# A change to a kernel

A Trainium2 kernel in Tile. Each change is traced through the code before it is run; then its result is given, and at the end why.

## The inputs

The reference program's inputs, by name, type and shape:

~~~text
x: float32 [2, 128, 512]
ctx_1024: float32 [2, 2048, 512]
mask_BxS2_bk0: bool [2, 2048]
L0_xattn_g1: float32 [512]
L0_xattn_b1: float32 [512]
L0_xattn_g2: float32 [512]
L0_xattn_b2: float32 [512]
L0_xattn_Wq: float32 [512, 1024]
L0_xattn_Wkv: float32 [512, 2048]
L0_xattn_Wout: float32 [1024, 512]
L0_attn_qw: float32 [512, 512]
L0_attn_kw: float32 [512, 512]
L0_attn_vw: float32 [512, 512]
L0_attn_ow: float32 [512, 512]
L0_ffn_Wg: float32 [512, 2048]
L0_ffn_bg: float32 [2048]
L0_ffn_Wu: float32 [512, 2048]
L0_ffn_bu: float32 [2048]
L0_ffn_Wd: float32 [2048, 512]
L0_ffn_bd: float32 [512]
L0_ffn_Wq: float32 [512, 512]
L0_ffn_keys: float32 [4, 64, 2, 64]
L0_ffn_down_embed: float32 [2048, 512]
L0_ffn_up_embed: float32 [2048, 512]
~~~

## The kernel

This version passes the check below.

~~~python
from contextlib import ExitStack
import numpy as np
import concourse.bacc as bacc
import concourse.bass as bass
import concourse.tile as tile
from concourse import mybir
from concourse.bass import ds
from concourse.bass_utils import run_bass_kernel_spmd
F32 = mybir.dt.float32
F32R = mybir.dt.float32r
F16 = mybir.dt.float16
I32 = mybir.dt.int32
U32 = mybir.dt.uint32
U8 = mybir.dt.uint8
AF = mybir.ActivationFunctionType
ALU = mybir.AluOpType
AX = mybir.AxisListType
PSUM = bass.MemoryType.PSUM
P = 128
D = 512
KD = 4
NSLOT = 384
BIG = 1.0e30
EPS = 1e-5
WSCALE = 1024.0
C_X = 0
C_WO = 12
C_ATT = 16
C_PQ = 24
C_GU = 26
C_WD = 42
C_DN = 50
C_UP = 58
NCHUNK = 66
K_ID, K_TRI, K_IOTA, K_IC, K_IS, K_SG = 0, 128, 256, 640, 672, 675
K_BASE, K_ISB, K_P32, K_EB, K_GM = 676, 677, 679, 680, 681
K_CM, K_C, K_S, K_EH, K_END = 696, 824, 856, 872, 1384
def build(tc, x, ctx, mask, w, col, bdrow, keys, cst, out):
    with ExitStack() as es:
        _build(es, tc, x, ctx, mask, w, col, bdrow, keys, cst, out)
def _build(es, tc, x, ctx, mask, w, col, bdrow, keys, cst, out):
    nc = tc.nc
    V, S, G, T, SY = nc.vector, nc.scalar, nc.gpsimd, nc.tensor, nc.sync
    cp = es.enter_context(tc.tile_pool(name="cp", bufs=1))
    sm = es.enter_context(tc.tile_pool(name="sm", bufs=2))
    rawp = es.enter_context(tc.tile_pool(name="rawp", bufs=4))
    ring1 = es.enter_context(tc.tile_pool(name="ring1", bufs=9))
    xe = ExitStack()
    xa = xe.enter_context(tc.tile_pool(name="xa", bufs=1))
    pj = xe.enter_context(tc.tile_pool(name="pj", bufs=3, space=PSUM))
    sc = xe.enter_context(tc.tile_pool(name="sc", bufs=2, space=PSUM))
    pt = xe.enter_context(tc.tile_pool(name="pt", bufs=2, space=PSUM))
    pv = xe.enter_context(tc.tile_pool(name="pv", bufs=1, space=PSUM))
    xs = cp.tile([P, 2, D], F32, name="xs")
    for b in range(2):
        SY.dma_start(xs[:, b, :], x[b])
    mki = xa.tile([P, 8], I32, name="mki")
    S.dma_start(mki[:], mask)
    mk8 = mki[:].bitcast(U8)
    cs = cp.tile([P, K_END], F32, name="cs")
    S.dma_start(cs[:, :K_CM], cst[:, :K_CM])
    colt = cp.tile([P, 48], F32, name="colt")
    S.dma_start(colt[:], col)
    ident = cs[:, K_ID:K_ID + P]
    iota = cs[:, K_IOTA:K_IOTA + NSLOT]
    neghalf = cp.tile([P, 4], F32, name="neghalf")
    G.memset(neghalf[:], -0.5)
    ones = xa.tile([P, P], F32, name="ones")
    G.memset(ones[:], 1.0)
    warm = cp.tile([P, 1], F32, name="warm")
    S.activation(warm[:], neghalf[:, 0:1], AF.Exp)
    raws, parts = {}, {}
    rings = [ring1]
    limit = [0]
    def fetch(i):
        if i not in raws and i not in parts and i < NCHUNK:
            r = rawp.tile([P, 1024], F32, tag="raw", name=f"raw{i}")
            SY.dma_start(r[:], w[i])
            raws[i] = r
    def split(dst_h, dst_l, src, he=None, le=None):
        if he == "g":
            G.tensor_copy(dst_h, src)
        else:
            S.activation(dst_h, src, AF.Copy)
        (G if le == "g" else V).tensor_tensor(dst_l, src, dst_h.bitcast(F32), ALU.subtract)
    order = [c for g in range(4) for c in (C_X + 3 * g, C_X + 3 * g + 1, C_X + 3 * g + 2)]
    for g in range(4):
        order.insert(min(3 * g + 5, len(order)) + g, C_WO + g)
    order += list(range(C_ATT, C_GU))
    for j in range(8):
        order += [C_GU + 2 * j, C_GU + 2 * j + 1] + ([C_WD + j - 1] if j else [])
    order += [C_DN, C_WD + 7]
    for j in range(1, 8):
        order += [C_DN + j, C_UP + j - 1]
    order.append(C_UP + 7)
    at = {c: n for n, c in enumerate(order)}
    limit[0] = at[C_PQ - 1]
    def chunk(i, look=2):
        for c in order[at[i]:at[i] + look + 1]:
            if c in parts or at[c] > limit[0]:
                continue
            for f in order[at[c]:at[c] + 2]:
                fetch(f)
            r = raws.pop(c)
            ring = rings[-1] if c >= C_PQ and at[c] % 5 == 0 else ring1
            h = ring.tile([P, 1024], F32R, tag="wh", name=f"wh{c}")
            l = ring.tile([P, 1024], F32R, tag="wl", name=f"wl{c}")
            with tc.high_priority(offset=-LATER * (at[c] - at[i])):
                S.activation(h[:], r[:], AF.Copy)
                for n in range(2):
                    v = slice(512 * n, 512 * n + 512)
                    (G if c in POOL_CHUNKS else V).tensor_tensor(l[:, v], r[:, v], h[:, v].bitcast(F32), ALU.subtract)
            parts[c] = (h, l)
        return parts[i]
    def view(i, k):
        h, l = chunk(i)
        return [t[:].rearrange("p (k n) -> p k n", k=k) for t in (h, l)]
    cols256 = lambda i: view(i, 4)
    rows256 = lambda i: view(i, 2)
    def mm3(o, lh, ll, rh, rl, first, last):
        T.matmul(o, lhsT=lh, rhs=rh, start=first, stop=False)
        T.matmul(o, lhsT=lh, rhs=rl, start=False, stop=False)
        T.matmul(o, lhsT=ll, rhs=rh, start=False, stop=last)
    def ln_rows(dsts, srcs, mul=1.0, add=EPS):
        n = len(srcs)
        mv = sm.tile([P, n, 2], F32, tag="mv", name="mv")
        for i, s in enumerate(srcs):
            st = sm.tile([P, 6], F32, tag="st", name="st")
            V.bn_stats(st[:], s)
            V.bn_aggr(mv[:, i, :], st[:])
        rs = sm.tile([P, n], F32, tag="rs", name="rs")
        V.tensor_scalar(rs[:], mv[:, :, 1], mul, add, ALU.mult, ALU.add)
        G.tensor_tensor(rs[:], rs[:], neghalf[:, :n], ALU.pow)
        for i, (d, s) in enumerate(zip(dsts, srcs)):
            V.tensor_scalar(d, s, mv[:, i, 0:1], rs[:, i:i + 1], ALU.subtract, ALU.mult)
    LN2 = dict(mul=1.0 + EPS, add=EPS * EPS)
    fetch(0)
    cnt = xa.tile([P, 1], F32, name="cnt")
    V.tensor_reduce(cnt[:], mk8, AX.X, ALU.add)
    tot = xa.tile([P, 2], F32, name="tot")
    V.tensor_scalar(tot[:], cs[:, K_ISB:K_ISB + 2], cnt[:], None, ALU.mult)
    po = pv.tile([P, 512], F32, tag="pv", name="po")
    T.matmul(po[:, 0:1], lhsT=cs[:, K_TRI:K_TRI + P], rhs=cnt[:], start=True, stop=True)
    T.matmul(po[:, 2:4], lhsT=ones[:], rhs=tot[:], start=True, stop=True)
    off = xa.tile([P, 4], F32, name="off")
    V.tensor_copy(off[:, 0:1], po[:, 0:1])
    V.tensor_copy(off[:, 2:4], po[:, 2:4])
    ov = cp.tile([P, 4], F32, name="ov")
    V.tensor_scalar(ov[:, 0:2], off[:, 2:4], 256.5, None, ALU.is_gt)
    V.tensor_tensor(ov[:, 2:3], off[:, 2:3], off[:, 3:4], ALU.add)
    V.scalar_tensor_tensor(out=ov[:, 2:3], in0=ov[:, 2:3], scalar=NSLOT + 0.5, in1=ov[:, 0:1], op0=ALU.is_gt, op1=ALU.max)
    V.tensor_tensor(ov[:, 0:1], ov[:, 2:3], ov[:, 1:2], ALU.max)
    ovi = cp.tile([P, 1], I32, name="ovi")
    V.tensor_copy(ovi[:], ov[:, 0:1])
    V.tensor_scalar(ov[:, 3:4], ov[:, 0:1], -1.0, 1.0, ALU.mult, ALU.add)
    nofl = ov[:, 3:4]
    vov = nc.values_load(ovi[0:1, 0:1], min_val=0, max_val=1,
                         skip_runtime_bounds_check_because="computed as 0 or 1 above")
    with tc.If(vov > 0):
        with tc.tile_pool(name="fb", bufs=1) as fb:
            general_path(tc, fb, (pj, sc, pt, pv), xs, ctx, mask, w, cs, colt, neghalf, LN2)
    lth = xa.tile([P, KD, 256], F32R, name="lth")
    ltl = xa.tile([P, KD, 256], F32R, name="ltl")
    def transpose_affine(rows, n, gcol, bcol, hi, lo):
        for k in range(KD):
            p = pt.tile([P, 512], F32, tag="pt", name="pt")
            for i in range(n):
                T.transpose(p[:, P * i:P * i + P], rows(i)[:, P * k:P * k + P], ident)
            y = sm.tile([P, 384], F32, tag="y", name="y")
            S.activation(y[:, :P * n], p[:, :P * n], AF.Identity, bias=colt[:, bcol + k:bcol + k + 1],
                         scale=colt[:, gcol + k:gcol + k + 1])
            split(hi[:, k, :], lo[:, k, :], y[:, :P * n])
    la = rawp.tile([P, 2, D], F32, tag="raw", name="la")
    for b in range(2):
        ln_rows([la[:, b, :]], [xs[:, b, :]], **LN2)
    transpose_affine(lambda i: la[:, i, :], 2, 8, 12, lth, ltl)
    mk = xa.tile([P, 32], F32, name="mk")
    V.tensor_copy(mk[:], mk8)
    ca = xa.tile([P, 48], F32, name="ca")
    cb = xa.tile([P, 48], F32, name="cb")
    G.memset(ca[:, 0:16], 0.0)
    G.memset(cb[:, 0:16], 0.0)
    V.tensor_copy(ca[:, 16:48], mk8)
    src, dst = ca, cb
    for d in (1, 2, 4, 8, 16):
        V.tensor_tensor(dst[:, 16:48], src[:, 16:48], src[:, 16 - d:48 - d], ALU.add)
        src, dst = dst, src
    Dm = xa.tile([P, 36], F32, name="Dm")
    V.tensor_tensor(Dm[:, 0:32], src[:, 16:48], mk[:], ALU.mult)
    sg = cs[:, K_SG:K_SG + 1]
    ed = xa.tile([P, 4], F32, name="ed")
    V.tensor_scalar(ed[:, 0:1], off[:, 0:1], sg, cs[:, K_BASE:K_BASE + 1], ALU.mult, ALU.add)
    V.scalar_tensor_tensor(out=ed[:, 1:2], in0=cnt[:], scalar=sg, in1=ed[:, 0:1], op0=ALU.mult, op1=ALU.add)
    V.tensor_tensor(ed[:, 2:3], ed[:, 0:1], ed[:, 1:2], ALU.min)
    V.tensor_tensor(ed[:, 3:4], ed[:, 0:1], ed[:, 1:2], ALU.max)
    G.tensor_copy(Dm[:, 32:33], sg)
    V.tensor_tensor(Dm[:, 33:34], cs[:, K_EB:K_EB + 1], off[:, 0:1], ALU.subtract)
    G.tensor_copy(Dm[:, 34:36], cs[:, K_P32:K_P32 + 2])
    A = xa.tile([P, NSLOT], F32, name="A")
    V.tensor_scalar(A[:], iota, ed[:, 2:3], None, ALU.is_ge)
    V.scalar_tensor_tensor(out=A[:], in0=iota, scalar=ed[:, 3:4], in1=A[:], op0=ALU.is_lt, op1=ALU.mult)
    pg = pv.tile([P, 3, 64], F32, tag="pv", name="pg")
    for j in range(3):
        T.matmul(pg[:, j, 0:36], lhsT=A[:, P * j:P * j + P], rhs=Dm[:], start=True, stop=True)
    gt = xa.tile([P, 3, 36], F32, name="gt")
    V.tensor_copy(gt[:], pg[:, :, 0:36])
    tg = xa.tile([P, 3], F32, name="tg")
    V.tensor_tensor(tg[:], gt[:, :, 32], cs[:, K_IS:K_IS + 3], ALU.mult)
    V.scalar_tensor_tensor(out=tg[:], in0=tg[:], scalar=-1.0, in1=gt[:, :, 33], op0=ALU.add, op1=ALU.add)
    eq = xa.tile([P, 3, 32], F32, name="eq")
    V.tensor_tensor(eq[:], gt[:, :, 0:32], tg[:].unsqueeze(2).to_broadcast((P, 3, 32)), ALU.is_equal)
    V.tensor_tensor(eq[:], eq[:], cs[:, K_IC:K_IC + 32].unsqueeze(1).to_broadcast((P, 3, 32)), ALU.mult)
    ci = xa.tile([P, 3], F32, name="ci")
    V.tensor_reduce(ci[:], eq[:], AX.X, ALU.add)
    V.tensor_tensor(ci[:], ci[:], gt[:, :, 34], ALU.add)
    ri = xa.tile([P, 3], U32, name="ri")
    V.tensor_scalar_min(ri[:], ci[:], 4095.0)
    cr = xa.tile([P, 3, D], F32, name="cr")
    for j in range(3):
        G.indirect_dma_start(
            out=cr[:, j, :], out_offset=None, in_=ctx,
            in_offset=bass.IndirectOffsetOnAxis(ap=ri[:, j:j + 1], axis=0),
        )
    bias = xa.tile([P, 2, NSLOT], F32, name="bias")
    G.memset(bias[:, 0, 0:P], 0.0)
    G.memset(bias[:, 1, 256:384], 0.0)
    V.tensor_scalar(bias[:, 0, P:384], iota[:, 0:256], off[:, 2:3], -BIG, ALU.is_ge, ALU.mult)
    n1 = xa.tile([P, 1], F32, name="n1")
    V.tensor_scalar(n1[:], off[:, 3:4], -1.0, float(NSLOT), ALU.mult, ALU.add)
    V.tensor_scalar(bias[:, 1, 0:256], iota[:, P:384], n1[:], -BIG, ALU.is_lt, ALU.mult)
    x1 = cp.tile([P, 2, D], F32, name="x1")
    xp = xe.enter_context(tc.tile_pool(name="xp", bufs=1))
    gp = xe.enter_context(tc.tile_pool(name="gp", bufs=2))
    hp = xe.enter_context(tc.tile_pool(name="hp", bufs=3))
    cth = xp.tile([P, KD, NSLOT], F32R, name="cth")
    ctl = xp.tile([P, KD, NSLOT], F32R, name="ctl")
    def wout(g, b, oh, ol):
        wo = rows256(C_WO + g)
        p = pj.tile([P, D], F32, tag="pj", name="px1")
        for i in range(2):
            mm3(p[:], oh[:, b, i, :], ol[:, b, i, :], wo[0][:, i, :], wo[1][:, i, :], i == 0, i == 1)
        V.scalar_tensor_tensor(out=x1[:, b, :], in0=p[:], scalar=nofl, in1=(x1 if g else xs)[:, b, :],
                               op0=ALU.mult, op1=ALU.add)
    def project(g):
        qh = gp.tile([P, 2, 256], F32R, tag="qh", name=f"qh{g}")
        ql = gp.tile([P, 2, 256], F32R, tag="ql", name=f"ql{g}")
        kh = gp.tile([P, 2, 640], F32R, tag="kh", name=f"kh{g}")
        kl = gp.tile([P, 2, 640], F32R, tag="kl", name=f"kl{g}")
        vt = gp.tile([P, 5, 256], F32, tag="vt", name=f"vt{g}")
        wq = cols256(C_X + 3 * g)
        pq = pj.tile([P, 2, 256], F32, tag="pj", name="pq")
        for m in range(2):
            for k in range(KD):
                mm3(pq[:, m, :], wq[0][:, k, P * m:P * m + P], wq[1][:, k, P * m:P * m + P],
                    lth[:, k, :], ltl[:, k, :], k == 0, k == KD - 1)
        split(qh[:], ql[:], pq[:])
        wk = cols256(C_X + 3 * g + 1)
        pk = pj.tile([P, 2, 256], F32, tag="pj", name="pk")
        for m in range(2):
            for k in range(KD):
                mm3(pk[:, m, :], wk[0][:, k, P * m:P * m + P], wk[1][:, k, P * m:P * m + P],
                    lth[:, k, :], ltl[:, k, :], k == 0, k == KD - 1)
        for m in range(2):
            lat = lambda t: t[:, m, :].rearrange("p (a n) -> p a n", n=P)[:, 0:5:4, :]
            split(lat(kh), lat(kl), pk[:, m, :].rearrange("p (a n) -> p a n", n=P))
        wv = cols256(C_X + 3 * g + 2)
        def values(tiles, xh, xl, cols):
            p = pj.tile([P, 2, 256], F32, tag="pj", name="pvv")
            for i, (t, c) in enumerate(zip(tiles, cols)):
                for k in range(KD):
                    mm3(p[:, i, :], xh[:, k, c:c + P], xl[:, k, c:c + P], wv[0][:, k, :], wv[1][:, k, :],
                        k == 0, k == KD - 1)
            n = len(tiles)
            step_ = tiles[-1] - tiles[0] if n > 1 else 1
            S.activation(vt[:, tiles[0]:tiles[-1] + 1:step_, :], p[:, :n, :], AF.Copy)
        values([0, 4], lth, ltl, [0, P])
        if g == 0:
            for j in range(3):
                ln_rows([cr[:, j, :]], [cr[:, j, :]])
            transpose_affine(lambda i: cr[:, i, :], 3, 0, 4, cth, ctl)
        for m in range(2):
            p = pj.tile([P, NSLOT], F32, tag="pj", name="pkc")
            for k in range(KD):
                mm3(p[:], wk[0][:, k, P * m:P * m + P], wk[1][:, k, P * m:P * m + P],
                    cth[:, k, :], ctl[:, k, :], k == 0, k == KD - 1)
            split(kh[:, m, P:512], kl[:, m, P:512], p[:])
        values([1, 2], cth, ctl, [0, P])
        values([3], cth, ctl, [256])
        return qh, ql, kh, kl, vt
    def attend(g, qh, ql, kh, kl, vt):
        po = pv.tile([P, 2, 2, P], F32, tag="pv", name="po")
        oh = gp.tile([P, 2, 2, P], F32R, tag="oh", name=f"oh{g}")
        ol = gp.tile([P, 2, 2, P], F32R, tag="ol", name=f"ol{g}")
        for b in range(2):
            for m in range(2):
                pts = []
                for a in range(2):
                    r = 64 * a
                    s = sc.tile([P, NSLOT], F32, tag="sc", name="s")
                    qs = slice(P * b, P * b + P)
                    ks = slice(256 * b, 256 * b + NSLOT)
                    mm3(s[:], qh[r:r + 64, m, qs], ql[r:r + 64, m, qs],
                        kh[r:r + 64, m, ks], kl[r:r + 64, m, ks], True, True)
                    tt = hp.tile([P, NSLOT], F32, tag="tt", name="tt")
                    nm = hp.tile([P, 2], F32, tag="nm", name="nm")
                    V.tensor_tensor_reduce(out=tt[:], in0=s[:], in1=bias[:, b, :], scale=-0.125, scalar=3.0e38,
                                           op0=ALU.add, op1=ALU.min, accum_out=nm[:, 0:1])
                    S.activation(tt[:], tt[:], AF.Exp, bias=nm[:, 0:1], scale=-1.0, accum_out=nm[:, 1:2])
                    V.reciprocal(nm[:, 1:2], nm[:, 1:2])
                    V.tensor_scalar(tt[:], tt[:], nm[:, 1:2], None, ALU.mult)
                    p = pt.tile([P, 3, P], F32, tag="pt", name="ptp")
                    for j in range(3):
                        T.transpose(p[:, j, :], tt[:, P * j:P * j + P], ident)
                    pp = hp.tile([P, 3, P], F32, tag=f"pp{a}", name="pp")
                    if a == 0:
                        S.activation(pp[:], p[:], AF.Copy)
                    else:
                        V.tensor_copy(pp[:], p[:])
                    pts.append(pp)
                for j in range(3):
                    for a in range(2):
                        T.matmul(po[64 * a:64 * a + 64, b, m, :],
                                 lhsT=vt[:, 2 * b + j, 128 * m + 64 * a:128 * m + 64 * a + 64],
                                 rhs=pts[a][:, j, :], start=j == 0, stop=j == 2)
            split(oh[:, b], ol[:, b], po[:, b])
            if g == 3:
                wout(g, b, oh, ol)
                prio.append(tc.cur_priority)
        return oh, ol
    prio = []
    pend = None
    for g in range(4):
        qkv = project(g)
        if pend is not None:
            for b in range(2):
                wout(g - 1, b, *pend)
        pend = attend(g, *qkv)
    SY.dma_start(cs[:, K_CM:K_END], cst[:, K_CM:K_END])
    xe.close()
    ring2 = es.enter_context(tc.tile_pool(name="ring2", bufs=2, side=RIGHT, reuse_waits="tile"))
    rings.append(ring2)
    limit[0] = at[C_PQ] + AHEAD
    fp = es.enter_context(tc.tile_pool(name="fp", bufs=1, side=RIGHT, reuse_waits="tile"))
    x2 = cp.tile([P, 2, D], F32, name="x2")
    fh = fp.tile([P, KD, 2, P], F32R, name="fh")
    fl = fp.tile([P, KD, 2, P], F32R, name="fl")
    bd = fp.tile([P, D], F32, name="bd")
    kb = fp.tile([P, 4, P], F32, name="kb")
    qt = fp.tile([P, 4, 2, P], F32, name="qt")
    io16 = fp.tile([P, P], F16, name="io16")
    G.tensor_copy(io16[:], iota[:, 0:P])
    gm16 = fp.tile([P, 4, 16], F16, name="gm16")
    G.tensor_copy(gm16[:], cs[:, K_GM:K_GM + 4].unsqueeze(2).to_broadcast((P, 4, 16)))
    i8 = cs[:, K_IC:K_IC + 8]
    ctab = cs[:, K_C:K_C + 32].unsqueeze(1).to_broadcast((P, 16, 32))
    stab = cs[:, K_S:K_S + 16].unsqueeze(1).to_broadcast((P, 16, 16))
    cmask = cs[:, K_CM:K_CM + P]
    rscale = 1.0 / float(np.sqrt(np.float32(32.0)))
    sels = []
    class Batch:
        def __init__(self, b, a1, a2, pb, pw):
            self.b, self.a1, self.a2, self.pb, self.pw = b, a1, a2, pb, pw
        def one(self, shape, dt, tag, name=None):
            return self.a1.tile(shape, dt, tag=f"{tag}{self.b}", name=name or tag)
        def two(self, shape, dt, tag):
            return self.a2.tile(shape, dt, tag=f"{tag}{self.b}", name=tag)
        def bank(self, name):
            return self.pw[self.b].tile([P, 4, P], F32, tag=f"w{self.b}", name=name)
        def norm_t(self, src, hi, lo):
            n = self.one([P, D], F32, "t2", "lnx")
            mv = sm.tile([P, 2], F32, tag=f"mv{self.b}", name="mv")
            st = sm.tile([P, 6], F32, tag=f"st{self.b}", name="st")
            rs = sm.tile([P, 1], F32, tag=f"rs{self.b}", name="rs")
            V.bn_stats(st[:], src)
            V.bn_aggr(mv[:], st[:])
            V.tensor_scalar_add(rs[:], mv[:, 1:2], EPS)
            G.tensor_tensor(rs[:], rs[:], neghalf[:, :1], ALU.pow)
            V.tensor_scalar(n[:], src, mv[:, 0:1], rs[:], ALU.subtract, ALU.mult)
            p = self.bank("plt")
            for k in range(KD):
                T.transpose(p[:, k, :], n[:, P * k:P * k + P], ident)
            split(hi, lo, p[:])
        def proj(self, i, xh, xl):
            p = self.bank("pqkv")
            o = p[:].rearrange("p c n -> p (c n)")
            for c in range(2):
                ww = rows256(C_ATT + 2 * i + c)
                for j in range(2):
                    k = 2 * c + j
                    mm3(o, xh[:, k, :], xl[:, k, :], ww[0][:, j, :], ww[1][:, j, :], k == 0, k == 3)
            return o
        def rope(self, o):
            t1 = self.one([P, 16, 32], F32, "t1")
            t2 = self.one([P, 16, 16, 2], F32, "t2")
            p3 = o.rearrange("p (h d) -> p h d", h=16)
            p4 = o.rearrange("p (h d two) -> p h d two", h=16, two=2)
            V.tensor_tensor(t1[:], p3, ctab, ALU.mult)
            V.scalar_tensor_tensor(out=t2[:, :, :, 0], in0=p4[:, :, :, 1], scalar=-1.0, in1=stab,
                                   op0=ALU.mult, op1=ALU.mult)
            V.tensor_tensor(t2[:, :, :, 1], p4[:, :, :, 0], stab, ALU.mult)
            V.tensor_tensor(t1[:], t1[:], t2[:].rearrange("p h d two -> p h (d two)"), ALU.add)
            return t1
        def heads_t(self, t1, i):
            pp = self.bank("pqt")
            for c in range(4):
                T.transpose(pp[:, c, :], t1[:, 4 * c:4 * c + 4, :].rearrange("p h d -> p (h d)"), ident)
            r = self.one([P, KD, P], F32, f"r{i}_")
            S.activation(r[:], pp[:], AF.Copy)
            return r
        def scores(self, j):
            s = self.bank("sa")
            r = 32 * j
            for c in range(4):
                T.matmul(s[:, c, :], lhsT=self.q[r:r + 32, c, :], rhs=self.k[r:r + 32, c, :],
                         start=True, stop=True, tile_position=(r, 0))
            tt = self.two([P, 4, P], F32, "ta")
            for c in range(4):
                h = 4 * j + c
                V.tensor_tensor_reduce(out=tt[:, c, :], in0=s[:, c, :], in1=cmask, scale=-rscale,
                                       scalar=3.0e38, op0=ALU.add, op1=ALU.min, accum_out=self.nm[:, h:h + 1])
                S.activation(tt[:, c, :], tt[:, c, :], AF.Exp, bias=self.nm[:, h:h + 1], scale=-1.0,
                             accum_out=self.ns[:, h:h + 1])
            return tt
        def weigh(self, j, tt):
            p = self.bank("pat")
            for c in range(4):
                T.transpose(p[:, c, :], tt[:, c, :], ident)
            pp = self.two([P, 4, P], F32, "pa")
            if j in DVE_COPIES:
                V.tensor_copy(pp[:], p[:])
            else:
                S.activation(pp[:], p[:], AF.Copy)
            for c in range(4):
                h = 4 * c + j
                T.matmul(self.po[32 * c:32 * c + 32, j, :], lhsT=self.va[:, 32 * h:32 * h + 32], rhs=pp[:, c, :],
                         start=True, stop=True, tile_position=(0, 32 * c))
        def attention(self):
            b = self.b
            xh = self.one([P, KD, P], F32R, "xh")
            xl = self.one([P, KD, P], F32R, "xl")
            self.norm_t(x1[:, b, :], xh[:], xl[:])
            yield
            qo = self.proj(0, xh, xl)
            q = self.rope(qo)
            yield
            ko = self.proj(1, xh, xl)
            self.q = self.heads_t(q, 0)
            yield
            k = self.rope(ko)
            vo = self.proj(2, xh, xl)
            yield
            self.va = self.one([P, D], F32, "va")
            S.activation(self.va[:], vo, AF.Copy)
            self.k = self.heads_t(k, 1)
            self.po = self.pb.tile([P, 4, P], F32, tag=f"o{b}", name="pao")
            self.nm = self.one([P, 16], F32, "nm")
            self.ns = self.one([P, 16], F32, "ns")
            yield
            pend = []
            for j in range(4):
                pend.append(self.scores(j))
                yield
                if j >= LAG:
                    self.weigh(j - LAG, pend[j - LAG])
                    yield
            for j in range(4 - LAG, 3):
                self.weigh(j, pend[j])
                yield
            V.reciprocal(self.ns[:], self.ns[:])
            p = self.bank("pns")
            T.transpose(p[0:16, 0, :], self.ns[:], ident)
            nt = self.one([16, P], F32, "nt")
            V.tensor_copy(nt[:], p[0:16, 0, :])
            yield
            self.weigh(3, pend[3])
            p = self.bank("pnr")
            for j in range(4):
                T.matmul(p[:, j, :], lhsT=cs[0:16, K_EH + P * j:K_EH + P * j + P], rhs=nt[:], start=True, stop=True)
            nr = self.one([P, 4, P], F32, "r0_", "nr")
            S.activation(nr[:], p[:], AF.Copy)
            yield
            on = self.one([P, 4, P], F32, "t1", "on")
            V.tensor_tensor(on[:], self.po[:], nr[:], ALU.mult)
            oh = self.one([P, KD, P], F32R, "xh", "oh")
            ol = self.one([P, KD, P], F32R, "xl", "ol")
            split(oh[:], ol[:], on[:])
            yield
            o = self.proj(3, oh, ol)
            V.tensor_tensor(x2[:, b, :], x1[:, b, :], o, ALU.add)
            yield
            self.norm_t(x2[:, b, :], fh[:, :, b, :], fl[:, :, b, :])
    with ExitStack() as ae:
        pw = [ae.enter_context(tc.tile_pool(name="pw0", bufs=3, space=PSUM, reuse_waits="tile"))]
        pb = ae.enter_context(tc.tile_pool(name="pb", bufs=1, space=PSUM, reuse_waits="tile"))
        pw.append(ae.enter_context(tc.tile_pool(name="pw1", bufs=3, space=PSUM, reuse_waits="tile")))
        a1 = ae.enter_context(tc.tile_pool(name="a1", bufs=1, reuse_waits="tile"))
        a2 = ae.enter_context(tc.tile_pool(name="a2", bufs=3, reuse_waits="tile"))
        SY.dma_start(kb[:], keys)
        SY.dma_start(bd[:], bdrow.partition_broadcast(P))
        tc.cur_priority = prio[0]
        steps = [Batch(b, a1, a2, pb, pw).attention() for b in range(2)]
        ET = mybir.EngineType
        with tc.manual_schedule(engines={ET.PE, ET.DVE, ET.Activation, ET.Pool}):
            for b in STEPS:
                next(steps[b], None)
            for t in steps:
                for _ in t:
                    pass
        tc.cur_priority += PAUSE
        limit[0] = NCHUNK
    pf = es.enter_context(tc.tile_pool(name="pf", bufs=1, space=PSUM, reuse_waits="tile"))
    pj = es.enter_context(tc.tile_pool(name="pj2", bufs=4, space=PSUM, reuse_waits="tile"))
    pt = es.enter_context(tc.tile_pool(name="pt2", bufs=2, space=PSUM, reuse_waits="tile"))
    fq = es.enter_context(tc.tile_pool(name="fq", bufs=1, reuse_waits="tile"))
    f3 = es.enter_context(tc.tile_pool(name="f3", bufs=3, reuse_waits="tile"))
    f5 = es.enter_context(tc.tile_pool(name="f5", bufs=2, reuse_waits="tile"))
    f4 = es.enter_context(tc.tile_pool(name="f4", bufs=6, reuse_waits="tile"))
    fs = es.enter_context(tc.tile_pool(name="fs", bufs=1, reuse_waits="tile"))
    for b in range(2):
        G.tensor_tensor(x2[:, b, :], x2[:, b, :], bd[:], ALU.add)
    flat = lambda t, k: t[:, k, :, :].rearrange("p b n -> p (b n)")
    acc = [pf.tile([P, D], F32, name=f"acc{b}") for b in range(2)]
    gtb = fq.tile([P, 16, 2, 4, 32], F32, name="gtb")
    def route(b, t0):
        bt, whl = sels[b]
        ts = slice(t0, t0 + 8)
        eh = f5.tile([P, 8, 16], F16, tag="eh", name="eh")
        V.tensor_tensor(eh[:], bt[:, 1, ts].unsqueeze(2).to_broadcast((P, 8, 16)),
                        iota[:, 0:16].unsqueeze(1).to_broadcast((P, 8, 16)), ALU.is_equal)
        rq = f5.tile([P, 2, 8, 16], F16, tag="rq", name="rq")
        V.tensor_tensor(rq[:], eh[:].unsqueeze(1).to_broadcast((P, 2, 8, 16)),
                        whl[:, :, ts].unsqueeze(3).to_broadcast((P, 2, 8, 16)), ALU.mult)
        rr = f5.tile([P, 2, 8, 4, 16], F16, tag="rr", name="rr")
        for q in range(2):
            V.tensor_tensor(rr[:, q], rq[:, q].unsqueeze(2).to_broadcast((P, 8, 4, 16)),
                            gm16[:].unsqueeze(1).to_broadcast((P, 8, 4, 16)), ALU.mult)
        p = pt.tile([P, 8, 64], F32, tag="pt", name="pgt")
        for i in range(8):
            t = t0 + i
            oh_ = f4.tile([P, P], F16, tag="ohl", name="ohl")
            V.tensor_scalar(oh_[:], io16[:], bt[:, 0, t:t + 1], None, ALU.is_equal)
            for q in range(2):
                T.matmul(p[:, i, :], lhsT=oh_[:], rhs=rr[:, q, i].rearrange("p g e -> p (g e)"),
                         start=q == 0, stop=q == 1)
        S.activation(gtb[:, :, b, :, t0:t0 + 8].rearrange("p e g t -> p t g e"),
                     p[:].rearrange("p t (g e) -> p t g e", e=16), AF.Copy)
    def one(shape, dt, tag):
        return fs.tile(shape, dt, tag=tag, name=tag)
    def query():
        for c in range(2):
            wq = cols256(C_PQ + c)
            p = pj.tile([P, 2, 256], F32, tag="pj", name="ppq")
            for m in range(2):
                for k in range(KD):
                    mm3(p[:, m, :], wq[0][:, k, P * m:P * m + P], wq[1][:, k, P * m:P * m + P],
                        flat(fh, k), flat(fl, k), k == 0, k == KD - 1)
            S.activation(qt[:, 2 * c:2 * c + 2, :, :].rearrange("p m b n -> p m (b n)"), p[:], AF.Copy)
    def select(b):
        p = pt.tile([P, 4, P], F32, tag="pt", name="psim")
        for c in range(4):
            T.matmul(p[:, c, :], lhsT=qt[:, c, b, :], rhs=kb[:, c, :], start=True, stop=True)
        sim = one([P, 8, 64], F32, "sim")
        S.activation(sim[:].rearrange("p a n -> p (a n)"), p[:].rearrange("p c n -> p (c n)"), AF.Copy)
        m8 = one([P, 8, 8], F32, "m8")
        x8 = one([P, 8, 8], U32, "x8")
        for i in range(8):
            V.max(m8[:, i, :], sim[:, i, :])
            V.max_index(x8[:, i, :], m8[:, i, :], sim[:, i, :])
        xf = one([P, 2, 4, 8], F32, "xf")
        V.tensor_copy(xf[:].rearrange("p q h k -> p (q h) k"), x8[:])
        sums = one([P, 4, 8, 8], F32, "sums")
        V.tensor_tensor(sums[:], m8[:, 0:4, :].unsqueeze(3).to_broadcast((P, 4, 8, 8)),
                        m8[:, 4:8, :].unsqueeze(2).to_broadcast((P, 4, 8, 8)), ALU.add)
        s8 = one([P, 4, 8], F32, "s8")
        p8 = one([P, 4, 8], U32, "p8")
        for h in range(4):
            row = sums[:, h, :, :].rearrange("p i j -> p (i j)")
            V.max(s8[:, h, :], row)
            V.max_index(p8[:, h, :], s8[:, h, :], row)
        pij = one([P, 2, 32], U32, "pij")
        pf = p8[:].rearrange("p h k -> p (h k)")
        V.tensor_single_scalar(pij[:, 0], pf, 3, op=ALU.logical_shift_right)
        V.tensor_single_scalar(pij[:, 1], pf, 7, op=ALU.bitwise_and)
        pfl = one([P, 2, 32], F32, "pfl")
        V.tensor_copy(pfl[:], pij[:])
        ixy = one([P, 2, 32], F32, "ixy")
        for q in range(2):
            eqt = one([P, 4, 8, 8], F32, "eqt")
            V.tensor_tensor(eqt[:].rearrange("p h k i -> p (h k) i"), pfl[:, q].unsqueeze(2).to_broadcast((P, 32, 8)),
                            i8.unsqueeze(1).to_broadcast((P, 32, 8)), ALU.is_equal)
            V.tensor_tensor(eqt[:], eqt[:], xf[:, q].unsqueeze(2).to_broadcast((P, 4, 8, 8)), ALU.mult)
            V.tensor_reduce(ixy[:, q], eqt[:].rearrange("p h k i -> p (h k) i"), AX.X, ALU.add)
        blk = one([P, 3, 32], F32, "blk")
        ef = one([P, 32], F32, "ef")
        V.scalar_tensor_tensor(out=ef[:], in0=ixy[:, 0], scalar=64.0, in1=ixy[:, 1], op0=ALU.mult, op1=ALU.add)
        ei = one([P, 3, 32], U32, "ei")
        V.tensor_scalar_min(ei[:, 2, :], ef[:], 2047.0)
        V.tensor_single_scalar(ei[:, 0, :], ei[:, 2, :], 127, op=ALU.bitwise_and)
        V.tensor_single_scalar(ei[:, 1, :], ei[:, 2, :], 7, op=ALU.logical_shift_right)
        V.tensor_copy(blk[:, 0:2, :], ei[:, 0:2, :])
        wx = one([P, 4, 8], F32, "wx")
        V.tensor_tensor(wx[:], s8[:], s8[:, :, 0:1].to_broadcast((P, 4, 8)), ALU.subtract)
        S.activation(wx[:], wx[:], AF.Exp)
        ws = one([P, 4], F32, "ws")
        V.tensor_reduce(ws[:], wx[:], AX.X, ALU.add)
        V.reciprocal(ws[:], ws[:])
        V.scalar_tensor_tensor(out=blk[:, 2, :].rearrange("p (h k) -> p h k", h=4), in0=wx[:], scalar=WSCALE,
                               in1=ws[:].unsqueeze(2).to_broadcast((P, 4, 8)), op0=ALU.mult, op1=ALU.mult)
        bt = fp.tile([P, 3, 32], F32, name=f"bt{b}")
        V.transpose(bt[:].rearrange("p a n -> p (a n)"), blk[:].rearrange("p a n -> p (a n)"))
        w16 = one([P, 32], F16, "w16")
        V.tensor_copy(w16[:], bt[:, 2, :])
        whl = fp.tile([P, 2, 32], F32, name=f"whl{b}")
        V.tensor_copy(whl[:, 0, :], w16[:])
        V.tensor_tensor(whl[:, 1, :], bt[:, 2, :], whl[:, 0, :], ALU.subtract)
        sels.append((bt, whl))
    n_acc = [0, 0]
    def accumulate(steps):
        for b in range(2):
            for hh, hl, wh, wl in steps:
                mm3(acc[b][:], hh[:, P * b:P * b + P], hl[:, P * b:P * b + P], wh, wl, n_acc[b] == 0, n_acc[b] == 31)
                n_acc[b] += 1
    def hidden(j):
        wg = cols256(C_GU + 2 * j)
        wu = cols256(C_GU + 2 * j + 1)
        steps = []
        for m in range(2):
            p = pj.tile([P, 2, 256], F32, tag="pj", name="pgu")
            for i, ww in enumerate((wg, wu)):
                for k in range(KD):
                    mm3(p[:, i, :], ww[0][:, k, P * m:P * m + P], ww[1][:, k, P * m:P * m + P],
                        flat(fh, k), flat(fl, k), k == 0, k == KD - 1)
            c = 2 * j + m
            sg_ = f3.tile([P, 256], F32, tag="sg", name="sg")
            S.activation(sg_[:], p[:, 0, :], AF.Silu, bias=colt[:, 16 + c:17 + c])
            hf = f3.tile([P, 256], F32, tag="hf", name="hf")
            V.scalar_tensor_tensor(out=hf[:], in0=p[:, 1, :], scalar=colt[:, 32 + c:33 + c], in1=sg_[:],
                                   op0=ALU.add, op1=ALU.mult)
            hh = f3.tile([P, 256], F32R, tag="hh", name="hh")
            hl = f3.tile([P, 256], F32R, tag="hl", name="hl")
            split(hh[:], hl[:], hf[:])
            steps.append((hh, hl))
        return lambda: rows256(C_WD + j), steps
    def experts(j):
        wdn = cols256(C_DN + j)
        p = pj.tile([P, 2, 256], F32, tag="pj", name="pdn")
        for m in range(2):
            for k in range(KD):
                mm3(p[:, m, :], wdn[0][:, k, P * m:P * m + P], wdn[1][:, k, P * m:P * m + P],
                    flat(fh, k), flat(fl, k), k == 0, k == KD - 1)
        s_ = f5.tile([P, 2, 256], F32, tag="se", name="se")
        S.activation(s_[:], p[:], AF.Silu)
        V.scalar_tensor_tensor(out=s_[:], in0=gtb[:, 2 * j:2 * j + 2].rearrange("p e b g t -> p e (b g t)"),
                               scalar=1.0 / WSCALE, in1=s_[:], op0=ALU.mult, op1=ALU.mult)
        chh = f5.tile([P, 2, 256], F32R, tag="chh", name="chh")
        chl = f5.tile([P, 2, 256], F32R, tag="chl", name="chl")
        split(chh[:], chl[:], s_[:])
        return lambda: rows256(C_UP + j), [(chh[:, m, :], chl[:, m, :]) for m in range(2)]
    query()
    pend = None
    for n in range(16):
        cur = hidden(n) if n < 8 else experts(n - 8)
        if n < 2:
            select(n)
        for r in ROUTES.get(n, ()):
            route(r // 4, 8 * (r % 4))
        if pend is not None:
            wv = pend[0]()
            accumulate([(*s, wv[0][:, m, :], wv[1][:, m, :]) for m, s in enumerate(pend[1])])
        pend = cur
    wv = pend[0]()
    accumulate([(*s, wv[0][:, m, :], wv[1][:, m, :]) for m, s in enumerate(pend[1])])
    for b in range(2):
        o = f5.tile([P, D], F32, tag="o", name="o")
        V.tensor_tensor(o[:], x2[:, b, :], acc[b][:], ALU.add)
        SY.dma_start(out[b], o[:])
def general_path(tc, fb, psum, xs, ctx, mask, w, cs, colt, neghalf, LN2):
    nc = tc.nc
    V, S, G, T, SY = nc.vector, nc.scalar, nc.gpsimd, nc.tensor, nc.sync
    pj, sc, pt, pv = psum
    ident = cs[:, K_ID:K_ID + P]
    lat = fb.tile([P, D], F32, name="f_lat")
    lt = fb.tile([P, KD, P], F32, name="f_lt")
    wt = fb.tile([P, 4, 1024], F32, name="f_wt")
    wq, wk, wv = [wt[:, i, :].rearrange("p (k n) -> p k n", k=4) for i in range(3)]
    wo = wt[:, 3, :].rearrange("p (k n) -> p k n", k=2)
    qT = fb.tile([P, 2, P], F32, name="f_qT")
    kT = fb.tile([P, 2, P], F32, name="f_kT")
    vv = fb.tile([P, 256], F32, name="f_vv")
    mx = fb.tile([P, 4], F32, name="f_mx")
    ls = fb.tile([P, 4], F32, name="f_ls")
    acc = fb.tile([P, 4, 64], F32, name="f_acc")
    xt = fb.tile([P, KD, P], F32, name="f_xt")
    cx = fb.tile([P, D], F32, name="f_cx")
    tt = fb.tile([P, 4, P], F32, name="f_tt")
    pT = fb.tile([P, 4, P], F32, name="f_pT")
    m8 = fb.tile([P, P // 4], I32, name="f_m8")
    mb = fb.tile([P, P], F32, name="f_mb")
    t4 = fb.tile([P, 4], F32, name="f_t4")
    mn = fb.tile([P, 4], F32, name="f_mn")
    al = fb.tile([P, 4], F32, name="f_al")
    mv = fb.tile([P, 2], F32, name="f_mv")
    st = fb.tile([P, 6], F32, name="f_st")
    def norm_t(dst, rows, out, gcol, mul, add):
        V.bn_stats(st[:], rows)
        V.bn_aggr(mv[:], st[:])
        V.tensor_scalar(mv[:, 1:2], mv[:, 1:2], mul, add, ALU.mult, ALU.add)
        G.tensor_tensor(mv[:, 1:2], mv[:, 1:2], neghalf[:, 0:1], ALU.pow)
        V.tensor_scalar(out, rows, mv[:, 0:1], mv[:, 1:2], ALU.subtract, ALU.mult)
        p = pt.tile([P, 512], F32, tag="pt", name="fxt")
        for k in range(KD):
            T.transpose(p[:, P * k:P * k + P], out[:, P * k:P * k + P], ident)
        for k in range(KD):
            V.tensor_scalar(dst[:, k, :], p[:, P * k:P * k + P], colt[:, gcol + k:gcol + k + 1],
                            colt[:, gcol + 4 + k:gcol + 5 + k], ALU.mult, ALU.add)
    def proj_t(dst, wm, xx):
        p = pj.tile([P, 512], F32, tag="pj", name="fp")
        for m in range(2):
            for k in range(KD):
                T.matmul(p[:, P * m:P * m + P], lhsT=wm[:, k, P * m:P * m + P], rhs=xx[:, k, :],
                         start=k == 0, stop=k == KD - 1)
        V.tensor_copy(dst[:].rearrange("p m n -> p (m n)"), p[:, :256])
    def proj_n(dst, wm, xx):
        p = pj.tile([P, 512], F32, tag="pj", name="fp")
        for k in range(KD):
            T.matmul(p[:, :256], lhsT=xx[:, k, :], rhs=wm[:, k, :], start=k == 0, stop=k == KD - 1)
        V.tensor_copy(dst[:], p[:, :256])
    def step():
        for a in range(2):
            s = sc.tile([P, 2, P], F32, tag="sc", name="fs")
            for m in range(2):
                T.matmul(s[:, m, :], lhsT=qT[64 * a:64 * a + 64, m, :], rhs=kT[64 * a:64 * a + 64, m, :],
                         start=True, stop=True)
            V.scalar_tensor_tensor(out=tt[:, a:4:2, :], in0=s[:], scalar=0.125,
                                   in1=mb[:].unsqueeze(1).to_broadcast((P, 2, P)), op0=ALU.mult, op1=ALU.add)
        V.tensor_reduce(t4[:], tt[:], AX.X, ALU.max)
        V.tensor_tensor(mn[:], mx[:], t4[:], ALU.max)
        V.tensor_tensor(al[:], mx[:], mn[:], ALU.subtract)
        S.activation(al[:], al[:], AF.Exp)
        V.tensor_copy(mx[:], mn[:])
        V.tensor_tensor(tt[:], tt[:], mn[:].unsqueeze(2).to_broadcast((P, 4, P)), ALU.subtract)
        S.activation(tt[:], tt[:], AF.Exp)
        V.tensor_reduce(t4[:], tt[:], AX.X, ALU.add)
        V.tensor_tensor(ls[:], ls[:], al[:], ALU.mult)
        V.tensor_tensor(ls[:], ls[:], t4[:], ALU.add)
        p = pt.tile([P, 4, P], F32, tag="pt", name="fpt")
        for j in range(4):
            T.transpose(p[:, j, :], tt[:, j, :], ident)
        V.tensor_copy(pT[:], p[:])
        o = pv.tile([P, 4, 64], F32, tag="pv", name="fo")
        for j in range(4):
            T.matmul(o[:, j, :], lhsT=pT[:, j, :], rhs=vv[:, 64 * j:64 * j + 64], start=True, stop=True)
        V.tensor_tensor(acc[:], acc[:], al[:].unsqueeze(2).to_broadcast((P, 4, 64)), ALU.mult)
        V.tensor_tensor(acc[:], acc[:], o[:], ALU.add)
    for b in range(2):
        norm_t(lt, xs[:, b, :], lat[:], 8, **LN2)
        for g in range(4):
            for i, c in enumerate((C_X + 3 * g, C_X + 3 * g + 1, C_X + 3 * g + 2, C_WO + g)):
                SY.dma_start(wt[:, i, :], w[c])
            V.memset(mx[:], -BIG)
            V.memset(ls[:], 0.0)
            V.memset(acc[:], 0.0)
            V.memset(mb[:], 0.0)
            proj_t(qT, wq, lt)
            proj_t(kT, wk, lt)
            proj_n(vv, wv, lt)
            step()
            with tc.For_i(0, 16, 1) as it:
                SY.dma_start(cx[:], ctx[ds(it * P + 2048 * b, P), :])
                SY.dma_start(m8[:], mask.rearrange("(t p) n -> t (p n)", p=4)[ds(it + 16 * b, 1), :]
                             .rearrange("t n -> (t n)").partition_broadcast(P))
                V.tensor_copy(mb[:], m8[:].bitcast(U8))
                V.tensor_scalar(mb[:], mb[:], -1.0, BIG, ALU.add, ALU.mult)
                norm_t(xt, cx[:], cx[:], 0, 1.0, EPS)
                proj_t(kT, wk, xt)
                proj_n(vv, wv, xt)
                step()
            V.reciprocal(ls[:], ls[:])
            V.tensor_tensor(acc[:], acc[:], ls[:].unsqueeze(2).to_broadcast((P, 4, 64)), ALU.mult)
            p = pt.tile([P, 2, P], F32, tag="pt", name="fot")
            for m in range(2):
                T.transpose(p[:, m, :], acc[:, 2 * m:2 * m + 2, :].rearrange("p a n -> p (a n)"), ident)
            V.tensor_copy(qT[:], p[:])
            o = pj.tile([P, 512], F32, tag="pj", name="fpo")
            for m in range(2):
                T.matmul(o[:], lhsT=qT[:, m, :], rhs=wo[:, m, :], start=m == 0, stop=m == 1)
            V.tensor_tensor(xs[:, b, :], xs[:, b, :], o[:], ALU.add)
RIGHT = "right"
LAG = 2
STEPS = [int(c) for c in '01000110001010001001010110']
AHEAD = 2
DVE_COPIES = (1, 3)
SHIFT = 50
PAUSE = 0
ROUTES = {1: [0, 1], 2: [2, 3], 3: [4], 4: [5], 5: [6], 6: [7]}
LATER = 60
POOL_CHUNKS = {0, 1, 2, 26, 27, 28, 29, 42, 30, 31, 43} | set(range(34, 66, 4))
POOL_HIGH = set()
def constants():
    c = np.zeros((P, K_END), np.float32)
    p = np.arange(P)
    c[:, K_ID:K_ID + P] = np.eye(P)
    c[:, K_TRI:K_TRI + P] = (p[:, None] < p[None, :]) & (p[:, None] // 64 == p[None, :] // 64)
    c[:, K_IOTA:K_IOTA + NSLOT] = np.arange(NSLOT)
    c[:, K_IC:K_IC + 32] = np.arange(32)
    c[:, K_IS:K_IS + 3] = p[:, None] + P * np.arange(3)
    lo = p < 64
    c[:, K_SG] = np.where(lo, 1, -1)
    c[:, K_BASE] = np.where(lo, 0, NSLOT)
    c[:, K_ISB] = lo
    c[:, K_ISB + 1] = ~lo
    c[:, K_P32] = 32 * p
    c[:, K_EB] = np.where(lo, 2, NSLOT + 1)
    c[:, K_GM:K_GM + 4] = (p[:, None] // 32) == np.arange(4)
    c[:, K_CM:K_CM + P] = np.where(p[:, None] >= p[None, :], 0.0, -BIG)
    inv = (np.float32(1.0) / np.power(np.float32(10000.0), np.arange(0, 32, 2, dtype=np.float32) / np.float32(32.0)))
    fr = (p.astype(np.float32)[:, None] * inv.astype(np.float32)[None, :]).astype(np.float32).astype(np.float64)
    c[:, K_C:K_C + 32] = np.repeat(np.cos(fr), 2, axis=1)
    c[:, K_S:K_S + 16] = np.sin(fr)
    for j in range(4):
        c[0:16, K_EH + P * j:K_EH + P * j + P] = np.arange(16)[:, None] == 4 * j + p[None, :] // 32
    return c
def layout(inputs):
    g = {k: np.asarray(v) for k, v in inputs.items()}
    n = lambda k: g["L0_" + k]
    def colc(a):
        return a.reshape(4, P, a.shape[1] // 256, 256).transpose(2, 1, 0, 3).reshape(-1, P, 1024)
    def rowc(a):
        return a.reshape(a.shape[0] // 256, 2, P, 512).transpose(0, 2, 1, 3).reshape(-1, P, 1024)
    wkv = n("xattn_Wkv")
    xq = np.stack([colc(n("xattn_Wq")), colc(wkv[:, :1024]), colc(wkv[:, 1024:])], axis=1).reshape(12, P, 1024)
    ow = n("attn_ow").reshape(4, 4, 32, 512).transpose(1, 0, 2, 3).reshape(512, 512)
    gu = np.stack([colc(n("ffn_Wg")), colc(n("ffn_Wu"))], axis=1).reshape(16, P, 1024)
    w = np.concatenate([
        xq, rowc(n("xattn_Wout")), rowc(n("attn_qw")), rowc(n("attn_kw")), rowc(n("attn_vw")), rowc(ow),
        colc(n("ffn_Wq")), gu, rowc(n("ffn_Wd")), colc(n("ffn_down_embed").T), rowc(n("ffn_up_embed")),
    ], axis=0)
    k4 = lambda a: a.reshape(-1, P).T
    col = np.concatenate([k4(n("xattn_g1")), k4(n("xattn_b1")), k4(n("xattn_g2")), k4(n("xattn_b2")),
                          k4(n("ffn_bg")), k4(n("ffn_bu"))], axis=1)
    keys = n("ffn_keys")
    kb = np.zeros((P, 4, P), np.float32)
    for p in range(2):
        for hp in range(2):
            for a in range(2):
                kb[64 * a:64 * a + 64, 2 * p + hp, 64 * a:64 * a + 64] = keys[2 * hp + a, :, p, :].T
    c = np.ascontiguousarray
    return {
        "x": c(g["x"]), "ctx": c(g["ctx_1024"].reshape(4096, 512)),
        "mask": c(g["mask_BxS2_bk0"]).view(np.int32).reshape(P, 8),
        "w": c(w), "col": c(col), "bdrow": c(n("ffn_bd")), "keys": kb, "cst": constants(),
    }
def kernel(**inputs):
    arrays = layout(inputs)
    nc = bacc.Bacc("TRN2", target_bir_lowering=False, num_devices=1)
    aps = {k: nc.dram_tensor(k, a.shape, mybir.dt.from_np(a.dtype), kind="ExternalInput").ap()
           for k, a in arrays.items()}
    out = nc.dram_tensor("out", (2, P, D), F32, kind="ExternalOutput").ap()
    with tile.TileContext(nc) as tc:
        build(tc, out=out, **aps)
    r = run_bass_kernel_spmd(nc, [arrays], core_ids=[0])
    return r.results[0]["out"]
~~~

## The check

Each version is built for the chip and then run in the instruction-level simulator with its race detector on. The run must end, and the outputs must be finite and agree with the reference within bounds. A version can fail by a data race, a semaphore race, a deadlock, NaN or inf, wrong values, a read of memory that it has not written, or a refusal by the build. The simulator fills memory that was never written with NaN and refuses most reads of bytes that still belong to an earlier tile. Tile gives a tile its slot at its first write; tiles of one tag take their slots in the order in which the code first writes them, while other ready work may be reordered; a deadlock over slots is found when the kernel is built.

## Change 1, to the kernel above

~~~diff
--- before.py
+++ after.py
@@ -1,3 +1,4 @@
+import itertools
 from contextlib import ExitStack
 import numpy as np
 import concourse.bacc as bacc
@@ -72,6 +73,7 @@
     raws, parts = {}, {}
     rings = [ring1]
     limit = [0]
+    behind = []
     def fetch(i):
         if i not in raws and i not in parts and i < NCHUNK:
             r = rawp.tile([P, 1024], F32, tag="raw", name=f"raw{i}")
@@ -81,8 +83,8 @@
         if he == "g":
             G.tensor_copy(dst_h, src)
         else:
-            S.activation(dst_h, src, AF.Copy)
-        (G if le == "g" else V).tensor_tensor(dst_l, src, dst_h.bitcast(F32), ALU.subtract)
+            ih = S.activation(dst_h, src, AF.Copy)
+        return (G if le == "g" else V).tensor_tensor(dst_l, src, dst_h.bitcast(F32), ALU.subtract)
     order = [c for g in range(4) for c in (C_X + 3 * g, C_X + 3 * g + 1, C_X + 3 * g + 2)]
     for g in range(4):
         order.insert(min(3 * g + 5, len(order)) + g, C_WO + g)
@@ -102,10 +104,13 @@
             for f in order[at[c]:at[c] + 2]:
                 fetch(f)
             r = raws.pop(c)
-            ring = rings[-1] if c >= C_PQ and at[c] % 5 == 0 else ring1
+            ring = rings[-1] if c in (C_PQ, C_PQ + 1, C_GU) or (c > C_GU and at[c] % 4 == 0) else ring1
             h = ring.tile([P, 1024], F32R, tag="wh", name=f"wh{c}")
             l = ring.tile([P, 1024], F32R, tag="wl", name=f"wl{c}")
-            with tc.high_priority(offset=-LATER * (at[c] - at[i])):
+            with ExitStack() as ord:
+                ord.enter_context(tc.high_priority(offset=-LATER * (at[c] - at[i])))
+                for q in behind[:3 if c in behind[3:] else 0]:
+                    ord.enter_context(tc.issue_after(q))
                 S.activation(h[:], r[:], AF.Copy)
                 for n in range(2):
                     v = slice(512 * n, 512 * n + 512)
@@ -337,9 +342,9 @@
         pend = attend(g, *qkv)
     SY.dma_start(cs[:, K_CM:K_END], cst[:, K_CM:K_END])
     xe.close()
-    ring2 = es.enter_context(tc.tile_pool(name="ring2", bufs=2, side=RIGHT, reuse_waits="tile"))
+    ring2 = es.enter_context(tc.tile_pool(name="ring2", bufs=3, side=RIGHT, reuse_waits="tile"))
     rings.append(ring2)
-    limit[0] = at[C_PQ] + AHEAD
+    limit[0] = NCHUNK
     fp = es.enter_context(tc.tile_pool(name="fp", bufs=1, side=RIGHT, reuse_waits="tile"))
     x2 = cp.tile([P, 2, D], F32, name="x2")
     fh = fp.tile([P, KD, 2, P], F32R, name="fh")
@@ -498,16 +503,26 @@
         SY.dma_start(kb[:], keys)
         SY.dma_start(bd[:], bdrow.partition_broadcast(P))
         tc.cur_priority = prio[0]
+        for c in order[at[C_ATT]:at[C_ATT] + AHEAD]:
+            chunk(c, 0)
+        early = iter(order[at[C_ATT] + AHEAD:])
         steps = [Batch(b, a1, a2, pb, pw).attention() for b in range(2)]
         ET = mybir.EngineType
         with tc.manual_schedule(engines={ET.PE, ET.DVE, ET.Activation, ET.Pool}):
             for b in STEPS:
-                next(steps[b], None)
+                if b == "p":
+                    chunk(next(early), 0)
+                else:
+                    next(steps[int(b)], None)
             for t in steps:
                 for _ in t:
                     pass
+        last = {}
+        for i in nc.cur_bb.bb.instructions:
+            last[i.engine] = i
+        behind += [last[e] for e in (ET.Activation, ET.DVE, ET.Pool)]
+        behind += list(itertools.islice(early, HELD))
         tc.cur_priority += PAUSE
-        limit[0] = NCHUNK
     pf = es.enter_context(tc.tile_pool(name="pf", bufs=1, space=PSUM, reuse_waits="tile"))
     pj = es.enter_context(tc.tile_pool(name="pj2", bufs=4, space=PSUM, reuse_waits="tile"))
     pt = es.enter_context(tc.tile_pool(name="pt2", bufs=2, space=PSUM, reuse_waits="tile"))
@@ -787,8 +802,9 @@
             V.tensor_tensor(xs[:, b, :], xs[:, b, :], o[:], ALU.add)
 RIGHT = "right"
 LAG = 2
-STEPS = [int(c) for c in '01000110001010001001010110']
-AHEAD = 2
+STEPS = '010001000p100p100p010010p10p10110'
+HELD = 6
+AHEAD = 10
 DVE_COPIES = (1, 3)
 SHIFT = 50
 PAUSE = 0
~~~

### Trace

1. Hunks, in order.
- `import itertools`; `behind = []`: host-side names.
- `split`: binds `ih` and returns the subtract instruction; the instructions are unchanged.
- `chunk`: chunks 24, 25, 26 and those above 26 with `at % 4 == 0` go to `rings[-1]`; `tc.issue_after(q)` wraps the split of listed chunks.
- `ring2` bufs 2 to 3 (tags `wh`, `wl`, right side); `limit[0] = NCHUNK` from here on.
- A loop `chunk(c, 0)` over ten chunks; "p" steps inside `manual_schedule`; `behind` filled; the late `limit[0]` line removed.
- `STEPS`, `HELD = 6`, `AHEAD = 10`.

2. The order. The inserts put chunks 12 to 15 at positions 5, 9, 13, 15, so `at[c] = c` for 16 to 29. Then 42@30, 30@31, 31@32, 43@33, 32@34, 33@35, 44@36, 34@37, 35@38, 45@39, 36@40, 37@41, 46@42, 38@43, 39@44, 47@45, 40@46, 41@47, 48@48, 50@49, 49@50, 51@51, 58@52, on to 65@65. The first `limit` is 23. The last call before `xe.close()` is `rows256(15)`, whose look of 2 reaches 17; by then 16 and 17 are split and 18 is fetched.

3. The batch steps. `STEPS` holds six "p". Without them it reads 010001000 100 100 010010 10 10110: 27 digits, 9 ones and 18 zeros. `attention` yields 5 + 4 + 2 + 1 + 4 = 16 times, so 17 calls finish it. Batch 0's extra call returns None, and `for _ in t` drains batch 1. The interleaving shifts, but each batch uses tags suffixed with `self.b` and its own `pw[self.b]`, so no value crosses between them.

4. What is split early. `order[16:26]` splits 18 to 25; 18 to 23 go to `ring1`, 24 and 25 to `ring2`. `early` starts at 26. Batch 0's `proj(1)` looks at most to position 21, already in `parts`. The "p" calls are 26, 27, 28, 29, 42, 30. `proj(3)` on chunk 23 looks to 25 and adds nothing. Rings: 26 `ring2`, 27 `ring1`, 28 `ring2` (28 % 4 == 0), 29, 42, 30 `ring1`.

5. Does `ring2` deadlock? It has three slots per tag, held by 24, 25, 26, so `wh28` and `wl28` need the slot of chunk 24. That slot is freed by the matmuls of `query()`, which read `flat(fh, k)` over both batches. `fh[:, :, 1, :]` is written by batch 1's last `norm_t`, which is traced after every "p" step. The split of 28 is the third "p", traced inside the block:
`with tc.manual_schedule(engines={ET.PE, ET.DVE, ET.Activation, ET.Pool})`.
It consists of `S.activation(h[:], r[:], AF.Copy)` on ScalarE and a GpSimd subtract, since 28 is in `POOL_CHUNKS`. Both engines are in the listed set. The Trainium skill page "TensorE: Matmul & The Clock Gate" states that the ACT and DVE queues are strict FIFO.

6. Following the chain. If the block issues in written order, the copy into `wh28` stands on ScalarE ahead of work that `fh` needs. Digits before the third "p": 010001000, 100, 100, so batch 0 has made 11 calls and batch 1 has made 4. Batch 1 has still to run `S.activation(self.va[:], vo, AF.Copy)`, every `AF.Exp` and the final `split(hi, lo, p[:])`, all on ScalarE behind the copy. The cycle is: `wh28` waits for release of `wh24`; that waits for `query()`; that waits for `fh`; that waits for ScalarE instructions queued behind `wh28`. The body of `manual_schedule` is not printed. The printed lines show that the `STEPS` string exists to fix the interleaving on exactly these engines, and that "p" is a position in that string. The line `tc.high_priority(offset=-LATER * (at[c] - at[i]))` changes nothing here: with `look=0` the offset is 0 and nothing is pushed later. `issue_after` does not apply, as `behind` is empty at that point.

7. How the passing version avoided this. Its limit was 26 during the block. `proj(3)` split 24 and 25 into `ring1` and `ring2` (25 % 5 == 0), never reaching 26. `ring1` then held 16 to 24, nine tiles in nine slots, and `ring2` one of two. No split inside the block waited on work after it; the change removes that property for chunk 28 alone.

8. `ring1` inside the block. With nine slots, the sequence 15, 16, …, 23 is followed by 27, 29, 42, 30, which can take the slots of 15, 16, 17, 18. Chunk 15 is released by `wout(3, b)`. Chunks 16 and 17 are last read by batch 1's `proj(0)`, its second call, before the first "p". Chunks 18 and 19 are read by its third call, before the second. Those four allocations close.

9. `rawp`, four slots. Each `chunk` fetches its own chunk and the next. `raw28` stays held until its split, so 29, 42, 30 fill the others and `raw31` waits; this adds to the stall of step 6 without being a separate fault. Every raw tile is written by its DMA before `raws.pop(c)` hands it to a reader.

10. `behind`. Three instructions are followed by the chunk numbers 31, 43, 32, 33, 44, 34. `c in behind[3:]` compares integers only, and `behind[:3]` are the last ACT, DVE and Pool instructions of the block. The edges point backwards in trace order and form no cycle of their own. `nc.cur_bb.bb.instructions` is not defined in the printed lines and no verdict rests on it.

11. Space. `ring2` grows by one slot of `wh` and one of `wl`, 2 × 4096 = 8192 bytes per partition. Attention phase, roughly: `cp` 14 KiB, `sm` 4, `rawp` 16, `ring1` 72, `ring2` 24, `fp` 12.5, `a1` 2 × 14.2, `a2` 24: about 195 KiB against about 208. Feed-forward phase: the same 142.5 plus 1.3 for `bt`, `whl`, `fq` 16, `f3` 12, `f5` 21.5, `f4` 1.5, `fs` 7: about 202 KiB. Both fit, unless the placement of pools fragments the range. PSUM is untouched.

12. Later chunks. The `ring2` sequence continues 31, 44, 36, 39, 48, 58, 60, 62, 64, each a few positions ahead of its reader and outside the manual block. Operands, engines and dtypes of the splits are as written before, so values are unaffected.

13. Weighing. No race, uninitialised read or wrong value arises from the printed lines. The fault ranked first is the slot cycle of steps 5 and 6: the fourth tile of a three-slot tag is first written inside the fixed-order block, while all three holders are released only after that block ends. It holds on every schedule that keeps the written order, and the build would find it. A refusal for space is a distant second. A pass would need the scheduler to defer the split of chunk 28 past the block. The forecast is a deadlock.

Verdict before the run: it deadlocks (chance of passing: 17 in 100).

### Result

The version was refused by the build.

~~~text
ValueError: Not enough space for pool "fs" with 6.84375 kb per partition, max_allocated=0 in MemoryType.SB. There was 5.9375 kb per partition left
  Pool allocated at kernel.py:533
  line 876, in kernel: build(tc, out=out, **aps)
  line 40, in build: with ExitStack() as es:
~~~

## Trying a fix

The build refuses pool "fs": it needs 6.84375 kb per partition and 5.9375 kb were left, 0.90625 kb short. The change set this off with `bufs=3` for `ring2`: one more `wh` and one more `wl` tile of 4 KiB take 8 KiB beside `fq`, `f3`, `f5`, `f4` and `fs`. Step 11 judged that this phase fits. A repair must free that kilobyte and keep the third slot. In `f5`, tag "o" reserves 2 × 2 KiB for the two output tiles, written after the last expert. Tag "se" has the same size and is idle by then, so sharing it frees 4 KiB. The refusal precedes scheduling, so the cycle of step 6 remains possible: `wh28` waits on chunk 24 inside the manual block. Chunk 28 therefore goes to `ring1`.

~~~diff
--- before.py
+++ after.py
@@ -105,5 +105,5 @@
                 fetch(f)
             r = raws.pop(c)
-            ring = rings[-1] if c in (C_PQ, C_PQ + 1, C_GU) or (c > C_GU and at[c] % 4 == 0) else ring1
+            ring = rings[-1] if c in (C_PQ, C_PQ + 1, C_GU) or (c > C_GU + 2 and at[c] % 4 == 0) else ring1
             h = ring.tile([P, 1024], F32R, tag="wh", name=f"wh{c}")
             l = ring.tile([P, 1024], F32R, tag="wl", name=f"wl{c}")
@@ -687,5 +687,5 @@
     accumulate([(*s, wv[0][:, m, :], wv[1][:, m, :]) for m, s in enumerate(pend[1])])
     for b in range(2):
-        o = f5.tile([P, D], F32, tag="o", name="o")
+        o = f5.tile([P, D], F32, tag="se", name="o")
         V.tensor_tensor(o[:], x2[:, b, :], acc[b][:], ALU.add)
         SY.dma_start(out[b], o[:])
~~~

Room for "fs" becomes 9.9375 kb against 6.84375. The outputs reuse slots whose last readers feed the final accumulation. In the block `ring2` holds only 24, 25 and 26. `STEPS` has five "p", so 27, 28, 29 and 42 take the `ring1` slots of 15 to 18, whose readers are all traced earlier. The remaining risk is an unseen ordering conflict from `issue_after` or the early splits, which weighs less than the two closed faults. Chance of passing: 80 in 100.

The patched version passed the check.

The run confirms that `fs` now fits and that the patched version passes, in the simulator and not on a chip. Sharing "se" cures the space fault and keeps the third `ring2` slot; it gives up separate slots for the outputs. "the two closed faults" overstates: no run showed the cycle on `wh28`, and moving chunk 28 to `ring1` guesses at the body of `manual_schedule`, which is not printed. No run tested that hunk alone.

## Why change 1 failed

The rule comes from the message: every SBUF pool open at once must fit in a partition. The Trainium skill page "SBUF — State Buffer" gives about 208 KiB usable. With `bufs=2` in `ring2`, the feed-forward phase of the original kernel totalled 205568 bytes, small tiles padded to 32, and that margin protected these lines. The third slot raises it to 213760. With "o" and "se" sharing slots it is 209664.

On a chip. The build refuses this version, so no program exists and nothing reaches a chip.

The trace in hindsight. Step 11 went wrong: "about 202 KiB. Both fit". It used "`cp` 14 KiB" and "`fp` 12.5" without listing tiles. `cp` holds `xs`, `x1` and `x2` at 4096 bytes each, `cs` at 5536 and 320 more: 17.7 KiB. `fp` holds `fh`, `fl`, `qt` at 4096, `bd`, `kb` at 2048 and 384 more: 16.4 KiB before `bt` and `whl`. About 7.6 KiB was missed, more than the assumed margin of 6; all these shapes are printed. Step 13 then called space "a distant second". The attention phase is about 204 KiB, not 195, and fits; there step 11 also gave `a1` as 2 × 14.2 KiB, while its tiles come to 14976 bytes per batch, 2 × 14.6.

Step 3 miscounted `STEPS`: five "p", 28 digits, 10 ones and 18 zeros. So in steps 4, 8 and 9 chunk 30 is not split inside the block, and in step 10 the held chunks are 30, 31, 43, 32, 33, 44.

The cycle of steps 5 and 6 is neither shown nor refuted: the first build stopped at space, and the patched version no longer puts chunk 28 in `ring2`.

To carry over. When a change raises `bufs` on a pool that stays open to the end, add up in bytes, tile by tile, every SBUF pool open in each later phase, including tiles that the code adds late to an early pool. Settle that sum before ranking a fault of scheduling.
